# A change to a kernel

A Trainium2 kernel in Tile for eight cores. Each change is traced through the code before it is run; then its result is given, and at the end why.

## The inputs

From the reference program:

~~~python
kernel_name = 'mk_macaron_d1_jaxref_r8_9120e1'
_drawn_inputs = setup_float32
def setup_float32(seed: int=0):
    np.random.seed(seed)
    _w = jnp.asarray
    def _L0_attn_setup():
        import jax, jax.numpy as jnp
        import numpy as np
        import math
        NUM_HEADS = 16
        ROPE_BASE = 10000.0
        def _rope_cos_sin(seq_len, head_dim, dtype):
            half = head_dim // 2
            inv_freq = 1.0 / ROPE_BASE ** (jnp.arange(0, head_dim, 2, dtype=jnp.float32) / head_dim)
            t = jnp.arange(seq_len, dtype=jnp.float32)
            freqs = jnp.einsum('i,j->ij', t, inv_freq)
            cos = jnp.cos(freqs).astype(dtype)[None, None]
            sin = jnp.sin(freqs).astype(dtype)[None, None]
            return (cos, sin)
        def _apply_rope(x, cos, sin):
            half = x.shape[-1] // 2
            x1, x2 = (x[..., :half], x[..., half:])
            return jnp.concatenate([x1 * cos - x2 * sin, x2 * cos + x1 * sin], axis=-1)
        key = jax.random.key(0)
        ks = jax.random.split(key, 5)
        B, S, H = (2, 256, 256)
        scale = 1.0 / math.sqrt(H)
        return {'hidden_states': jax.random.normal(ks[0], (B, S, H), dtype=jnp.float32), 'Wq': jax.random.normal(ks[1], (H, H), dtype=jnp.float32) * scale, 'Wk': jax.random.normal(ks[2], (H, H), dtype=jnp.float32) * scale, 'Wv': jax.random.normal(ks[3], (H, H), dtype=jnp.float32) * scale, 'Wo': jax.random.normal(ks[4], (H, H), dtype=jnp.float32) * scale}
    _L0_attn_in = _L0_attn_setup()
    def _L0_ffn_setup():
        import jax, jax.numpy as jnp
        import numpy as np
        B, S, D = (2, 128, 256)
        E, F, TOP_K = (8, 176, 2)
        key = jax.random.key(0)
        k1, k2, k3, k4, k5 = jax.random.split(key, 5)
        scale = 0.02
        return {'hidden_states': jax.random.normal(k1, (B, S, D), jnp.float32), 'gate_w': jax.random.normal(k2, (E, D), jnp.float32) * scale, 'w_gate': jax.random.normal(k3, (E, D, F), jnp.float32) * scale, 'w_up': jax.random.normal(k4, (E, D, F), jnp.float32) * scale, 'w_down': jax.random.normal(k5, (E, F, D), jnp.float32) * scale}
    _L0_ffn_in = _L0_ffn_setup()
    _d = {'L0_attn_hidden_states': _L0_attn_in['hidden_states'], 'L0_attn_Wq': _L0_attn_in['Wq'], 'L0_attn_Wk': _L0_attn_in['Wk'], 'L0_attn_Wv': _L0_attn_in['Wv'], 'L0_attn_Wo': _L0_attn_in['Wo'], 'L0_ffn_gate_w': _L0_ffn_in['gate_w'], 'L0_ffn_w_gate': _L0_ffn_in['w_gate'], 'L0_ffn_w_up': _L0_ffn_in['w_up'], 'L0_ffn_w_down': _L0_ffn_in['w_down']}
    _x0 = _d['L0_attn_hidden_states']
    _d['L0_attn_hidden_states'] = jax.random.normal(jax.random.fold_in(jax.random.key(0), 1), (4, 1024, 256), dtype=_x0.dtype)
    del _x0
    return _d
def setup_float32(seed=0):
    import zlib
    import numpy as np
    out = dict(_drawn_inputs(seed))
    spreads = {}
    factors = {'L0_ffn_gate_w': 6.682,
     'L0_ffn_w_gate': 5.861,
     'L0_ffn_w_up': 5.803,
     'L0_ffn_w_down': 5.792}
    for name, (base, spread) in spreads.items():
        noise = np.random.default_rng([zlib.crc32(name.encode()), seed]).standard_normal(out[name].shape)
        drawn = base * np.exp(spread * noise) if base else spread * noise
        out[name] = jnp.asarray(drawn.astype(out[name].dtype))
    for name, factor in factors.items():
        out[name] = (out[name] * factor).astype(out[name].dtype)
    return out
def setup_inputs():
    return {k: jnp.asarray(v).astype(jnp.bfloat16) for k, v in setup_float32(0).items()}
~~~

## The kernel

This version passes the check below.

~~~python
import ml_dtypes
import numpy as np
import concourse.bass as bass
from concourse import mybir
from concourse.libnrt import (
    PhysicalAddress,
    get_dma_mask_from_physical,
    logical_to_physical_core_id,
)
F32, BF16, F16 = mybir.dt.float32, mybir.dt.bfloat16, mybir.dt.float16
AF = mybir.ActivationFunctionType
ALU = mybir.AluOpType
AX = mybir.AxisListType
NODE = 128
P = 128
D = 256
E = 8
FF = 176
J = 11
HSC = 2.0**-6
def input_shard_spec():
    return {"L0_attn_hidden_states": (("core_a", "core_b"), None, None)}
def _tables():
    inv = 1.0 / 10000.0 ** (np.arange(0, 16, 2, dtype=np.float32) / np.float32(16))
    t = (2 * np.arange(512)[None, :] + np.arange(2)[:, None]).astype(np.float32)
    dim = np.arange(P) % 16
    ang = t[:, None, :] * inv[dim % 8].astype(np.float32)[None, :, None]
    sgn = np.where(dim < 8, -1.0, 1.0)[None, :, None]
    cs = np.stack([np.cos(ang), np.sin(ang) * sgn], 2)
    cs = cs.reshape(2, P, 2, 2, 256).transpose(0, 1, 3, 2, 4)
    return np.ascontiguousarray(cs.reshape(2, P, 1024)).astype(np.float16)
def _consts():
    k = np.arange(P)[:, None]
    q = np.arange(P)[None, :]
    return np.stack([k < q, k <= q]).astype(ml_dtypes.bfloat16)
def _head_parity():
    par = (np.arange(P) // 16) % 2
    return np.stack([par == 0, par == 1], 1).astype(np.float32)
def kernel(tc, ins, outs):
    nc = tc.nc
    out = outs[0]
    x_d = ins["L0_attn_hidden_states"]
    cs_d = nc.inline_tensor(_tables(), name="rope_cs")
    cn_d = nc.inline_tensor(_consts(), name="diag_consts")
    hp_d = nc.inline_tensor(_head_parity(), name="head_parity")
    pid = nc.sync.partition_id()
    par = pid % 2
    with (
        tc.sbuf_pool(name="per", bufs=1) as per,
        tc.sbuf_pool(name="tmp", bufs=3) as tmp,
        tc.sbuf_pool(name="ptp", bufs=4) as ptp,
        tc.psum_pool(name="pS", bufs=2) as pS,
        tc.psum_pool(name="pV", bufs=1) as pV,
        tc.psum_pool(name="pG", bufs=2) as pG,
        tc.psum_pool(name="pM", bufs=1) as pM,
    ):
        def T(shape, dt, name):
            return per.tile(shape, dt, name=name)
        gw = T([E, D], BF16, "gw")
        wgl = T([P, E, 2, FF], BF16, "wgl")
        wul = T([P, E, 2, FF], BF16, "wul")
        wd = T([P, J, D], BF16, "wd")
        wraw = T([P, 4, 2, D], BF16, "wraw")
        xs = T([P, 4, D], BF16, "xs")
        cs = T([P, 2, 512], F16, "cs")
        maskT = T([P, P], BF16, "maskT")
        hp = T([P, 2], F32, "hp")
        xv = x_d.rearrange("b (s p two) d -> two p (b s) d", p=P, two=2)
        nc.scalar.dma_start(out=gw[:], in_=ins["L0_ffn_gate_w"][:, :])
        nc.scalar.dma_start(out=wgl[:], in_=ins["L0_ffn_w_gate"].rearrange("e (p k) f -> p e k f", k=2))
        for hh in range(2):
            nc.sync.dma_start(out=xs[:, 2 * hh:2 * hh + 2, :], in_=xv[bass.ds(par, 1), :, 2 * hh:2 * hh + 2, :].rearrange("o p s d -> (o p) s d"))
        nc.sync.dma_start(out=wul[:], in_=ins["L0_ffn_w_up"].rearrange("e (p k) f -> p e k f", k=2))
        nc.sync.dma_start(out=wd[:], in_=ins["L0_ffn_w_down"].rearrange("e f d -> (e f) d").rearrange("(p j) d -> p j d", j=J))
        for i, n in ((1, "Wk"), (2, "Wv"), (0, "Wq"), (3, "Wo")):
            nc.sync.dma_start(out=wraw[:, i, :, :], in_=ins["L0_attn_" + n].rearrange("(a p) h -> p a h", p=P))
        nc.sync.dma_start(out=cs[:], in_=cs_d[bass.ds(par, 1), :, :].rearrange("o p (a c) -> (o p) a c", a=2))
        nc.sync.dma_start(out=maskT[:], in_=cn_d[bass.ds(par, 1), :, :].rearrange("o p c -> (o p) c"))
        nc.sync.dma_start(out=hp[:], in_=hp_d[:, :])
        warm = T([P, 512], BF16, "warm")
        nc.vector.memset(warm[:], 0.0)
        act0 = T([P, 8], F32, "act0")
        nc.scalar.activation(act0[:], warm[:, :8], AF.Silu)
        mhalf = T([P, 2], F32, "mhalf")
        nc.gpsimd.memset(mhalf[:], -0.5)
        idf = T([P, P], F32, "idf")
        nc.gpsimd.memset(idf[:], 0.0)
        nc.gpsimd.affine_select(idf[:], idf[:], pattern=[[-1, P]], compare_op=ALU.not_equal, fill=1.0, base=0, channel_multiplier=1)
        idh = T([P, P], F16, "idh")
        nc.vector.tensor_copy(idh[:], idf[:])
        idb = T([P, 2, P], BF16, "idb")
        nc.vector.tensor_copy(idb[:, 0, :], idf[:])
        sw = idb[:, 1, :].rearrange("p (h two d) -> p h two d", two=2, d=8)
        sf = idf[:].rearrange("p (h two d) -> p h two d", two=2, d=8)
        for t in range(2):
            nc.gpsimd.tensor_copy(sw[:, :, t, :], sf[:, :, 1 - t, :])
        ones2 = T([P, 2, 32], BF16, "ones2")
        nc.gpsimd.memset(ones2[:], 0.0)
        nc.gpsimd.memset(ones2[:, 0, 0:16], 1.0)
        nc.gpsimd.memset(ones2[:, 1, 16:32], 1.0)
        kvo = [T([P, 1536], F16, f"kvo{i}") for i in range(2)]
        kvt = [T([P, 1536], F16, f"kvt{i}") for i in range(2)]
        recv = [T([P, 8, n, D], BF16, f"recv{i}") for i, n in enumerate((2, 1, 1))]
        wT = T([P, 4, 2, 2, D], BF16, "wT")
        gT = T([P, 2, E], BF16, "gT")
        wg = T([P, 2, E, FF], BF16, "wg")
        wu = T([P, 2, E, FF], BF16, "wu")
        x1 = [T([P, 2, D], F32, f"x1_{i}") for i in range(2)]
        x2 = [T([P, 2, D], F32, f"x2_{i}") for i in range(2)]
        yb = [T([P, 2, D], BF16, f"yb_{i}") for i in range(2)]
        qz = [T([P, 2, 2, 256], F16, f"qz_{i}") for i in range(2)]
        ctxT = [T([P, 2, P], F16, f"ctx_{i}") for i in range(4)]
        uid = [0]
        done = set()
        LAG = 2
        def U(shape, dt, name):
            uid[0] += 1
            return per.tile(shape, dt, name=f"{name}_u{uid[0]}")
        def small(ps, shape, dt):
            return (pM if ps == "pm" else pV).tile(shape, dt, name=ps)
        def pair_T():
            pt = pV.tile([P, 2, E], BF16, name="pv")
            for k in range(2):
                nc.tensor.transpose(pt[:, k, :], gw[:, k:D:2], idb[:E, 0, :E])
            nc.vector.tensor_copy(gT[:], pt[:])
        def weights_T():
            for i in (1, 2, 0, 3):
                ns = 2 if i < 2 else 1
                for kh in range(2):
                    pt = pV.tile([P, 2, D], F32, name="pv")
                    for a in range(2):
                        nc.tensor.matmul(pt[:, :ns, a * P:(a + 1) * P], (wraw[:, i, a, kh:D:2] if i < 3 else wraw[:, i, a, kh * P:(kh + 1) * P]),
                                         idb[:, :ns, :], start=True, stop=True, skip_group_check=True)
                    nc.scalar.copy(wT[:, i, kh, :ns, :], pt[:, :ns, :])
                    yield
        def lnorm_T(src, ns, zT, ps):
            mv = U([P, ns, 2], F32, "mv")
            for s in range(ns):
                st = U([P, 6], F32, "bst")
                nc.vector.bn_stats(st[:], src[:, s, :])
                nc.vector.bn_aggr(mv[:, s, :], st[:])
            ve = U([P, ns], F32, "ve")
            nc.vector.tensor_scalar(ve[:], mv[:, :, 1], 1e-5, None, ALU.add)
            rs = U([P, ns], F32, "rs")
            nc.gpsimd.tensor_tensor(rs[:], ve[:], mhalf[:, :ns], ALU.pow)
            yield
            z = U([P, ns, D], F16, "z")
            pt = small(ps, [P, 2, ns * P], F16)
            for s in range(ns):
                nc.vector.tensor_scalar(z[:, s, :], src[:, s, :], mv[:, s, 0:1], rs[:, s:s + 1], ALU.subtract, ALU.mult)
                for k in range(2):
                    nc.tensor.transpose(pt[:, k, s * P:(s + 1) * P], z[:, s, k:D:2], idh[:])
            nc.scalar.copy(zT[:], pt[:])
            yield
        def ffn_in(src, ns, ps="pm"):
            st8 = {}
            n = ns * P
            zT = U([P, 2, n], F16, "zT")
            wb = U([P, n], F16, "wb")
            def steps():
                yield from lnorm_T(src, ns, zT, ps)
                lp = small(ps, [P, ns, E], F32)
                for s in range(ns):
                    for k in range(2):
                        nc.tensor.matmul(lp[:, s, :], zT[:, k, s * P:(s + 1) * P], gT[:, k, :], start=k == 0, stop=k == 1)
                lg = U([P, ns, E], F32, "lg")
                nc.vector.tensor_copy(lg[:], lp[:])
                mx = U([P, ns, 8], F32, "mx")
                for s in range(ns):
                    nc.vector.max(mx[:, s, :], lg[:, s, :])
                mid = U([P, ns], F32, "mid")
                nc.vector.tensor_tensor(mid[:], mx[:, :, 0], mx[:, :, 1], ALU.add)
                nc.vector.tensor_scalar(mid[:], mid[:], -0.5, None, ALU.mult)
                tw = U([P, ns, E], F32, "tw")
                em = U([P, ns, E], F32, "em")
                for s in range(ns):
                    nc.scalar.activation(tw[:, s, :], lg[:, s, :], AF.Tanh, bias=mid[:, s:s + 1])
                    nc.vector.tensor_scalar(em[:, s, :], lg[:, s, :], mx[:, s, 1:2], None, ALU.is_ge)
                yield
                wp = small(ps, [P, n], F32)
                for s in range(ns):
                    wrep = U([P, E, 16], F16, "wrep")
                    nc.vector.scalar_tensor_tensor(wrep[:], tw[:, s, :, None].broadcast_to([P, E, 16]), 1.0, em[:, s, :, None].broadcast_to([P, E, 16]), ALU.add, ALU.mult)
                    nc.tensor.matmul(wp[:, s * P:(s + 1) * P], wrep[:].rearrange("p e c -> p (e c)"), idh[:], start=True, stop=True)
                nc.scalar.copy(wb[:], wp[:])
                yield
            return zT, wb, steps()
        def ffn_out(src, dst, ns, zT, wb, plan, tag, silu, turn=(), lag=4):
            n = ns * P
            h = tmp.tile([P, J, n], F16, name="h", bufs=2)
            dp = None
            todo = []
            def down(j):
                nonlocal dp
                if dp is None:
                    dp = pM.tile([P, ns, D], F32, name="pm")
                for s in range(ns):
                    nc.tensor.matmul(dp[:, s, :], h[:, j, s * P:(s + 1) * P], wd[:, j, :], start=j == 0 and s == 0, stop=j == J - 1, skip_group_check=True)
            j0 = step = 0
            for which, nj in plan:
                nj = min(nj, J - j0)
                if nj == 0:
                    break
                if which == "st":
                    gu = pS.tile([P, 2 * 512 // (2 * n), 2, n], F32, name="st")
                else:
                    gu = pG.tile([P, 512 // (2 * n), 2, n], F32, name="gu")
                for jj in range(nj):
                    for i, w in enumerate((wg, wu)):
                        for k in range(2):
                            nc.tensor.matmul(gu[:, jj, i, :], w[:, k, :, :].rearrange("p e f -> p (e f)").rearrange("p (c j) -> p j c", j=J)[:, j0 + jj, :], zT[:, k, :], start=k == 0, stop=k == 1, skip_group_check=True)
                yield
                w_ = 512 if which == "st" else 256
                a = tmp.tile([P, w_], F32, name=f"aa{which}{tag}")[:, :nj * n].rearrange("p (a b) -> p a b", a=nj)
                b = tmp.tile([P, w_], F16, name=f"bb{which}{tag}")[:, :nj * n].rearrange("p (a b) -> p a b", a=nj)
                if silu:
                    nc.scalar.activation(a, gu[:, :nj, 0, :], AF.Silu)
                else:
                    t = tmp.tile([P, w_], F32, name=f"th{which}{tag}")[:, :nj * n].rearrange("p (a b) -> p a b", a=nj)
                    nc.scalar.activation(t, gu[:, :nj, 0, :], AF.Tanh, scale=0.5)
                    nc.vector.scalar_tensor_tensor(a, t, 1.0, gu[:, :nj, 0, :], ALU.add, ALU.mult)
                nc.vector.scalar_tensor_tensor(b, a, HSC, gu[:, :nj, 1, :], ALU.mult, ALU.mult)
                eng = nc.vector if step in turn else nc.gpsimd
                step += 1
                eng.tensor_tensor(h[:, j0:j0 + nj, :], b, wb[:, None, :].broadcast_to([P, nj, n]), ALU.mult)
                todo += range(j0, j0 + nj)
                while len(todo) > lag:
                    down(todo.pop(0))
                j0 += nj
                yield
            yield
            for j in todo:
                down(j)
            nc.vector.scalar_tensor_tensor(dst, dp[:], (0.25 if silu else 0.125) / HSC, src, ALU.mult, ALU.add)
            yield
        def rope(which, zT, hh, dst):
            ab = U([P, 2, 512], F16, "ab")
            raw = U([P, 2, 512], F16, "raw") if hh == 0 else None
            for m in range(2):
                qp = pG.tile([P, 512], F32, name="gu")
                for i in range(2):
                    for k in range(2):
                        nc.tensor.matmul(qp[:, i * 256:(i + 1) * 256], wT[:, which, k, i, m * P:(m + 1) * P], zT[:, k, :], start=k == 0, stop=k == 1, skip_group_check=True)
                if hh == 0:
                    nc.scalar.copy(raw[:, m, :], qp[:])
                nc.vector.tensor_tensor(ab[:, m, :], qp[:] if hh else raw[:, m, :], cs[:, hh, :], ALU.mult)
            nc.vector.tensor_tensor(dst, ab[:, :, :256], ab[:, :, 256:], ALU.add)
        def qkv(hh, ps="pm"):
            zT = U([P, 2, 256], F16, "z2T")
            yield from lnorm_T(x1[hh][:], 2, zT, ps)
            rope(1, zT, hh, kvo[hh][:, :512].rearrange("p (m c) -> p m c", m=2))
            yield
            vp = small(ps, [P, 2, D], F32)
            for s in range(2):
                for k in range(2):
                    nc.tensor.matmul(vp[:, s, :], zT[:, k, s * P:(s + 1) * P], wT[:, 2, k, 0, :], start=k == 0, stop=k == 1)
            vo = kvo[hh][:, 512:].rearrange("p (g c) -> p g c", c=64)
            vi = vp[:].rearrange("p s (r c) -> p (s r) c", c=32)
            for e in range(2):
                nc.scalar.copy(vo[:, :, e * 48:e * 48 + 16], vi[:, :, e * 16:e * 16 + 16])
            yield "kv"
            qf = U([P, 2, 256], F16, "qf")
            rope(0, zT, hh, qf[:])
            for e in range(2):
                nc.vector.tensor_scalar(qz[hh][:, :, e, :], qf[:], hp[:, e:e + 1], None, ALU.mult)
            yield
        def kT(kv, m, g, kb):
            off = m * 256 + (kb % 2) * P
            return kv[kb // 2][32 * g:32 * g + 32, off:off + P]
        def vS(kv, kb, h):
            off = 512 + (kb % 2) * 512 + h * 32
            return kv[kb // 2][:, off:off + 32]
        def attention(slots):
            units = []
            for s in slots:
                old = [(kv, kb) for kb in range(s) for kv in (kvo, kvt)]
                keys = {0: [(kvo, 0), (kvt, 0)], 1: old + [(kvo, 1), (kvt, 1)], 2: old + [(kvo, 2), (kvt, 2)], 3: [(kvo, 3), (kvt, 3)] + old}[s]
                units += [(s, i == 0, i == len(keys) - 1, *key) for i, key in enumerate(keys)]
            pvs = {}
            def scores(s, kv, kb, sp, pp):
                q0 = (s % 2) * P
                st = pS.tile([P, 2, 2, 2, P], F32, name="st")
                for m in range(2):
                    for e in range(2):
                        for b in range(2):
                            g = 2 * pp + b
                            nc.tensor.matmul(st[:, b, m, e, :], kT(kv, m, g, kb), qz[s // 2][32 * g:32 * g + 32, m, e, q0:q0 + P], start=True, stop=True, skip_group_check=True)
                half = sp[:, 2 * pp:2 * pp + 2, :, :, :]
                nc.scalar.activation(half.rearrange("p a b e q -> p (a b e q)"), st[:].rearrange("p a b e q -> p (a b e q)"), AF.Exp, scale=0.25)
                if kb == s:
                    dv = half.rearrange("p a b e q -> p (a b e) q")
                    if kv is kvo:
                        nc.gpsimd.affine_select(dv, dv, pattern=[[0, 8], [1, P]], compare_op=ALU.is_ge, fill=0.0, base=0, channel_multiplier=-1)
                    else:
                        nc.vector.tensor_tensor(dv, dv, maskT[:, None, :].broadcast_to([P, 8, P]), ALU.mult)
            def context(s, first, last, kv, kb, sp):
                if first:
                    pvs[s] = pV.tile([P, 2, 2, P], F32, name="pv")
                pv = pvs[s]
                for m in range(2):
                    for e in range(2):
                        for t in range(2):
                            for g in range(4):
                                lhs = vS(kv, kb, m * 8 + 2 * g + e) if t == 0 else ones2[:, e, :]
                                nc.tensor.matmul(pv[32 * g:32 * g + 32, m, t, :], lhs, sp[:, g, m, e, :],
                                                 start=first and m + e + t == 0, stop=last and m + e + t == 3, skip_group_check=True)
                if last:
                    rden = U([P, 2, P], F32, "rden")
                    nc.vector.reciprocal(rden[:], pv[:, :, 1, :])
                    nc.vector.tensor_tensor(ctxT[s][:], pv[:, :, 0, :], rden[:], ALU.mult)
                    done.add(s)
            sps = []
            for ui, (s, first, last, kv, kb) in enumerate(units):
                sp = ptp.tile([P, 4, 2, 2, P], BF16, name="sp")
                sps.append(sp)
                for pp in range(2):
                    scores(s, kv, kb, sp, pp)
                    if pp == 0:
                        yield
                if ui >= LAG:
                    context(*units[ui - LAG], sps[ui - LAG])
                yield
            for ui in range(max(0, len(units) - LAG), len(units)):
                context(*units[ui], sps[ui])
                yield
        def outproj(s0, ns):
            op = pM.tile([P, ns, D], F32, name="pm")
            for s in range(ns):
                for m in range(2):
                    nc.tensor.matmul(op[:, s, :], ctxT[s0 + s][:, m, :], wT[:, 3, m, 0, :], start=m == 0, stop=m == 1)
            sl = slice(s0 % 2, s0 % 2 + ns)
            nc.vector.tensor_tensor(x2[s0 // 2][:, sl, :], op[:], x1[s0 // 2][:, sl, :], ALU.add)
            yield
        def step(*gens):
            for g in gens:
                next(g, None)
        def until(s, a):
            while s not in done:
                next(a)
        def run(*gens):
            for g in gens:
                for _ in g:
                    pass
        def chain(*gens):
            for g in gens:
                yield from g
        def mix(a, na, b, nb):
            for i, _ in enumerate(a):
                if i % na == na - 1:
                    for _ in range(nb):
                        next(b, None)
        phys = [[logical_to_physical_core_id(l, n, trn_type="TRN2") for l in range(NODE)] for n in range(2)]
        with tc.collective(
            replica_groups=[list(range(8))], sems=6, shared_outs=[kvt[0][:], kvt[1][:], *[r[:] for r in recv]]
        ) as cc:
            def exchange(hh):
                for arm in tc.SwitchCoreId([mybir.EngineType.Pool], n=4 * NODE):
                    ph = phys[arm.node_id_4 & 1]
                    me = ph.index(arm.pa.phys)
                    dst = ph[me ^ 1]
                    pa = PhysicalAddress.from_phys(dst)
                    cc.remote_dma(kvt[hh][:], kvo[hh][:], remote_sem=cc.sems[hh], pid=pa.pnc, routing_id=pa.rid,
                                  dma_engine_mask=get_dma_mask_from_physical(arm.pa.phys, dst))
                cc.wait_inc(cc.sems[hh], 16, acquire=[kvt[hh][:]], expected_ns=3000)
            def send_out(i, s0, ns):
                y = yb[s0 // 2][:, s0 % 2:s0 % 2 + ns, :]
                for arm in tc.SwitchCoreId([mybir.EngineType.Pool], n=4 * NODE):
                    ph = phys[arm.node_id_4 & 1]
                    me = ph.index(arm.pa.phys)
                    r, base = me % 8, me - me % 8
                    dst = ph[base]
                    pa = PhysicalAddress.from_phys(dst)
                    if r:
                        cc.remote_dma(recv[i][:, r, :, :].rearrange("p s d -> p (s d)"), y.rearrange("p s d -> p (s d)"), remote_sem=cc.sems[2 + i],
                                      pid=pa.pnc, routing_id=pa.rid, dma_engine_mask=get_dma_mask_from_physical(arm.pa.phys, dst))
                    else:
                        total = sum(bin(get_dma_mask_from_physical(ph[base + q], dst)).count("1") for q in range(1, 8))
                        cc.wait_inc(cc.sems[2 + i], total, acquire=[recv[i][:]])
                ov = out.rearrange("b (s p two) d -> b two p s d", p=P, two=2)
                with tc.If(pid == 0):
                    for r in range(8):
                        src = y if r == 0 else recv[i][:, r, :, :]
                        nc.sync.dma_start(out=ov[r // 2, r % 2, :, s0:s0 + ns, :], in_=src)
            wps = pS.tile([P, 2, 512], F32, name="st")
            z0, w0, g0 = ffn_in(xs[:, 0:2, :], 2, "pv")
            z1, w1, g1 = ffn_in(xs[:, 2:4, :], 2, "pv")
            wt = weights_T()
            with tc.manual_schedule(engines={mybir.EngineType.PE, mybir.EngineType.Activation}):
                for i in range(12):
                    nc.tensor.matmul(wps[:, i % 2, :], warm[:, :P], warm[:], start=True, stop=True, skip_group_check=True)
                pair_T()
                step(g0)
                for w, wl in ((wg, wgl), (wu, wul)):
                    nc.vector.tensor_copy(w[:, 0, :, :], wl[:, :, 0, :])
                    nc.scalar.copy(w[:, 1, :, :], wl[:, :, 1, :])
                step(g0, g0)
                f0 = ffn_out(xs[:, 0:2, :], x1[0][:], 2, z0, w0, [("st", 2), ("gu", 1), ("gu", 1)] * 3, 0, True, (2, 5), 4)
                step(f0, g0, f0)
                step(f0, f0, g1, f0, f0)
                for i in range(2):
                    nc.gpsimd.memset(kvo[i][:, 512:], 0.0)
                step(f0, f0, g1)
                step(f0, f0, g1)
                step(f0, f0, wt, g1)
                step(f0, f0, wt, f0, f0, wt)
                f1 = ffn_out(xs[:, 2:4, :], x1[1][:], 2, z1, w1, [("st", 2)] * 6, 1, True, (2, 5), 3)
                step(wt, f1, wt, f1, wt)
                run(f0)
                q0 = qkv(0, "pv")
                step(q0, f1, wt, f1, wt)
                run(wt)
                step(q0, f1, f1)
                for tok in q0:
                    if tok == "kv":
                        break
                    step(f1, f1)
                exchange(0)
                step(f1)
                run(q0)
                a0 = attention((0, 1))
                step(f1, f1, f1, f1)
                step(a0, a0)
                run(f1)
                q1 = qkv(1)
                step(a0, a0)
                for tok in q1:
                    step(a0, a0)
                    if tok == "kv":
                        break
                exchange(1)
                mix(q1, 1, a0, 2)
                until(1, a0)
                run(a0)
                a1 = attention((2, 3))
                step(a1, a1)
                run(outproj(0, 2))
                step(a1, a1)
                z2, w2, g2 = ffn_in(x2[0][:], 2)
                mix(g2, 1, a1, 1)
                f2 = ffn_out(x2[0][:], yb[0][:], 2, z2, w2, [("gu", 1)] * 11, 0, False)
                for i in range(12):
                    step(f2, f2)
                    if i % 4 != 3:
                        step(a1)
                run(f2)
                until(2, a1)
                step(a1)
                run(outproj(2, 1))
                step(a1, a1)
                z3, w3, g3 = ffn_in(x2[1][:, 0:1, :], 1)
                mix(g3, 1, a1, 1)
                f3 = ffn_out(x2[1][:, 0:1, :], yb[1][:, 0:1, :], 1, z3, w3, [("gu", 2)] * 6, 1, False)
                mix(f3, 2, a1, 1)
                run(a1)
                nc.scalar.activation(act0[:], ctxT[3][:, 0, :8], AF.Silu)
                run(outproj(3, 1))
                z4, w4, g4 = ffn_in(x2[1][:, 1:2, :], 1)
                step(g4, g4, g4)
                f4 = ffn_out(x2[1][:, 1:2, :], yb[1][:, 1:2, :], 1, z4, w4, [("st", 4), ("gu", 2), ("gu", 2), ("st", 4)], 0, True, (1, 3), 12)
                step(f4)
                run(g4)
                run(f4)
            send_out(0, 0, 2)
            send_out(1, 2, 1)
            send_out(2, 3, 1)
~~~

## The check

Each version is built for the chip and then run in the instruction-level simulator with its race detector on. The run must end, and the outputs must be finite and agree with the reference within bounds. A version can fail by a data race, a semaphore race, a deadlock, NaN or inf, wrong values, a read of memory that it has not written, or a refusal by the build. The simulator fills memory that was never written with NaN and refuses most reads of bytes that still belong to an earlier tile. Tile gives a tile its slot at its first write; tiles of one tag take their slots in the order in which the code first writes them, while other ready work may be reordered; a deadlock over slots is found when the kernel is built. The race detector takes semaphore waits and drains, with what follows from them, as order. Queue order serves between TensorE's matmuls and transposes, except in the row-tile case below; on another engine it does not order a compute instruction's write after an earlier compute instruction's read, whatever the distance. It also counts as data races, when nothing orders them, two engines on one PSUM bank and 32-partition quadrant, reads included; two matmuls from different row tiles of one tiling mode into one bank and quadrant; and two Pool instructions in which different Q7 cores both read or both write the same 16 partitions, the cores being counted from each operand's start partition. A wait on an engine's compute instruction covers its earlier compute instructions. Most reads of SBUF or PSUM bytes last written under another tensor's name are refused, padding included.

## Change 1, to the kernel above

~~~diff
--- before.py
+++ after.py
@@ -71,9 +71,9 @@
         for hh in range(2):
             nc.sync.dma_start(out=xs[:, 2 * hh:2 * hh + 2, :], in_=xv[bass.ds(par, 1), :, 2 * hh:2 * hh + 2, :].rearrange("o p s d -> (o p) s d"))
         nc.sync.dma_start(out=wul[:], in_=ins["L0_ffn_w_up"].rearrange("e (p k) f -> p e k f", k=2))
-        nc.sync.dma_start(out=wd[:], in_=ins["L0_ffn_w_down"].rearrange("e f d -> (e f) d").rearrange("(p j) d -> p j d", j=J))
         for i, n in ((1, "Wk"), (2, "Wv"), (0, "Wq"), (3, "Wo")):
             nc.sync.dma_start(out=wraw[:, i, :, :], in_=ins["L0_attn_" + n].rearrange("(a p) h -> p a h", p=P))
+        nc.sync.dma_start(out=wd[:], in_=ins["L0_ffn_w_down"].rearrange("e f d -> (e f) d").rearrange("(p j) d -> p j d", j=J))
         nc.sync.dma_start(out=cs[:], in_=cs_d[bass.ds(par, 1), :, :].rearrange("o p (a c) -> (o p) a c", a=2))
         nc.sync.dma_start(out=maskT[:], in_=cn_d[bass.ds(par, 1), :, :].rearrange("o p c -> (o p) c"))
         nc.sync.dma_start(out=hp[:], in_=hp_d[:, :])
@@ -117,7 +117,7 @@
             uid[0] += 1
             return per.tile(shape, dt, name=f"{name}_u{uid[0]}")
         def small(ps, shape, dt):
-            return (pM if ps == "pm" else pV).tile(shape, dt, name=ps)
+            return {"pm": pM, "pv": pV, "gu": pG}[ps].tile(shape, dt, name=ps)
         def pair_T():
             pt = pV.tile([P, 2, E], BF16, name="pv")
             for k in range(2):
@@ -127,7 +127,7 @@
             for i in (1, 2, 0, 3):
                 ns = 2 if i < 2 else 1
                 for kh in range(2):
-                    pt = pV.tile([P, 2, D], F32, name="pv")
+                    pt = small(("pm", "pv")[kh], [P, 2, D], F32)
                     for a in range(2):
                         nc.tensor.matmul(pt[:, :ns, a * P:(a + 1) * P], (wraw[:, i, a, kh:D:2] if i < 3 else wraw[:, i, a, kh * P:(kh + 1) * P]),
                                          idb[:, :ns, :], start=True, stop=True, skip_group_check=True)
@@ -306,8 +306,10 @@
                                                  start=first and m + e + t == 0, stop=last and m + e + t == 3, skip_group_check=True)
                 if last:
                     rden = U([P, 2, P], F32, "rden")
-                    nc.vector.reciprocal(rden[:], pv[:, :, 1, :])
-                    nc.vector.tensor_tensor(ctxT[s][:], pv[:, :, 0, :], rden[:], ALU.mult)
+                    pvs_ = U([P, 2, 2, P], F32, "pvs")
+                    nc.vector.tensor_copy(pvs_[:], pv[:])
+                    nc.vector.reciprocal(rden[:], pvs_[:, :, 1, :])
+                    nc.vector.tensor_tensor(ctxT[s][:], pvs_[:, :, 0, :], rden[:], ALU.mult)
                     done.add(s)
             sps = []
             for ui, (s, first, last, kv, kb) in enumerate(units):
@@ -323,8 +325,8 @@
             for ui in range(max(0, len(units) - LAG), len(units)):
                 context(*units[ui], sps[ui])
                 yield
-        def outproj(s0, ns):
-            op = pM.tile([P, ns, D], F32, name="pm")
+        def outproj(s0, ns, ps="pm"):
+            op = small(ps, [P, ns, D], F32)
             for s in range(ns):
                 for m in range(2):
                     nc.tensor.matmul(op[:, s, :], ctxT[s0 + s][:, m, :], wT[:, 3, m, 0, :], start=m == 0, stop=m == 1)
@@ -381,81 +383,108 @@
                     for r in range(8):
                         src = y if r == 0 else recv[i][:, r, :, :]
                         nc.sync.dma_start(out=ov[r // 2, r % 2, :, s0:s0 + ns, :], in_=src)
+            def fs(f, n=1):
+                step(*[f] * (2 * n))
             wps = pS.tile([P, 2, 512], F32, name="st")
             z0, w0, g0 = ffn_in(xs[:, 0:2, :], 2, "pv")
             z1, w1, g1 = ffn_in(xs[:, 2:4, :], 2, "pv")
             wt = weights_T()
             with tc.manual_schedule(engines={mybir.EngineType.PE, mybir.EngineType.Activation}):
-                for i in range(12):
+                for i in range(10):
                     nc.tensor.matmul(wps[:, i % 2, :], warm[:, :P], warm[:], start=True, stop=True, skip_group_check=True)
                 pair_T()
                 step(g0)
-                for w, wl in ((wg, wgl), (wu, wul)):
-                    nc.vector.tensor_copy(w[:, 0, :, :], wl[:, :, 0, :])
-                    nc.scalar.copy(w[:, 1, :, :], wl[:, :, 1, :])
+                nc.vector.tensor_copy(wg[:, 0, :, :], wgl[:, :, 0, :])
+                nc.vector.tensor_copy(wg[:, 1, :, :], wgl[:, :, 1, :])
+                nc.vector.tensor_copy(wu[:, 0, :, :], wul[:, :, 0, :])
+                nc.scalar.copy(wu[:, 1, :, :], wul[:, :, 1, :])
                 step(g0, g0)
                 f0 = ffn_out(xs[:, 0:2, :], x1[0][:], 2, z0, w0, [("st", 2), ("gu", 1), ("gu", 1)] * 3, 0, True, (2, 5), 4)
-                step(f0, g0, f0)
-                step(f0, f0, g1, f0, f0)
+                step(wt, wt, f0, g0, f0, wt, wt)
+                fs(f0)
+                step(wt, wt)
+                step(wt, wt)
+                run(wt)
+                fs(f0)
                 for i in range(2):
                     nc.gpsimd.memset(kvo[i][:, 512:], 0.0)
-                step(f0, f0, g1)
-                step(f0, f0, g1)
-                step(f0, f0, wt, g1)
-                step(f0, f0, wt, f0, f0, wt)
+                for i in range(4):
+                    step(g1)
+                    fs(f0)
+                fs(f0)
                 f1 = ffn_out(xs[:, 2:4, :], x1[1][:], 2, z1, w1, [("st", 2)] * 6, 1, True, (2, 5), 3)
-                step(wt, f1, wt, f1, wt)
+                q0 = qkv(0, "pv")
+                step(f1)
                 run(f0)
-                q0 = qkv(0, "pv")
-                step(q0, f1, wt, f1, wt)
-                run(wt)
-                step(q0, f1, f1)
-                for tok in q0:
-                    if tok == "kv":
-                        break
-                    step(f1, f1)
+                step(f1, q0)
+                fs(f1)
+                step(q0)
+                fs(f1)
+                step(q0, f1)
+                step(q0)
                 exchange(0)
                 step(f1)
                 run(q0)
-                a0 = attention((0, 1))
-                step(f1, f1, f1, f1)
-                step(a0, a0)
+                fs(f1, 2)
+                at = attention((0, 1, 2, 3))
+                q1 = qkv(1)
+                def A(n):
+                    step(*[at] * n)
+                A(2)
                 run(f1)
-                q1 = qkv(1)
-                step(a0, a0)
-                for tok in q1:
-                    step(a0, a0)
-                    if tok == "kv":
-                        break
+                step(q1)
+                A(3)
+                step(q1)
+                A(2)
+                step(q1)
+                A(1)
+                step(q1)
                 exchange(1)
-                mix(q1, 1, a0, 2)
-                until(1, a0)
-                run(a0)
-                a1 = attention((2, 3))
-                step(a1, a1)
+                A(1)
+                run(q1)
+                A(9)
                 run(outproj(0, 2))
-                step(a1, a1)
                 z2, w2, g2 = ffn_in(x2[0][:], 2)
-                mix(g2, 1, a1, 1)
-                f2 = ffn_out(x2[0][:], yb[0][:], 2, z2, w2, [("gu", 1)] * 11, 0, False)
-                for i in range(12):
-                    step(f2, f2)
-                    if i % 4 != 3:
-                        step(a1)
+                step(g2)
+                A(2)
+                step(g2)
+                A(1)
+                step(g2)
+                f2 = ffn_out(x2[0][:], yb[0][:], 2, z2, w2, [("gu", 1)] * 11, 0, False, (), 3)
+                step(f2)
+                A(1)
+                step(g2, f2)
+                for i in range(7):
+                    A(1)
+                    fs(f2)
+                A(1)
+                run(outproj(2, 1, "gu"))
+                z3, w3, g3 = ffn_in(x2[1][:, 0:1, :], 1, "gu")
+                step(g3)
+                A(1)
+                fs(f2)
+                A(1)
+                step(g3)
+                fs(f2)
+                A(1)
+                step(g3)
+                fs(f2)
+                A(1)
+                run(g3)
                 run(f2)
-                until(2, a1)
-                step(a1)
-                run(outproj(2, 1))
-                step(a1, a1)
-                z3, w3, g3 = ffn_in(x2[1][:, 0:1, :], 1)
-                mix(g3, 1, a1, 1)
+                A(1)
                 f3 = ffn_out(x2[1][:, 0:1, :], yb[1][:, 0:1, :], 1, z3, w3, [("gu", 2)] * 6, 1, False)
-                mix(f3, 2, a1, 1)
-                run(a1)
+                for i in range(3):
+                    A(1)
+                    fs(f3)
+                run(at)
+                fs(f3)
+                run(outproj(3, 1, "pv"))
+                z4, w4, g4 = ffn_in(x2[1][:, 1:2, :], 1, "pv")
+                step(g4)
+                run(f3)
                 nc.scalar.activation(act0[:], ctxT[3][:, 0, :8], AF.Silu)
-                run(outproj(3, 1))
-                z4, w4, g4 = ffn_in(x2[1][:, 1:2, :], 1)
-                step(g4, g4, g4)
+                step(g4, g4)
                 f4 = ffn_out(x2[1][:, 1:2, :], yb[1][:, 1:2, :], 1, z4, w4, [("st", 4), ("gu", 2), ("gu", 2), ("st", 4)], 0, True, (1, 3), 12)
                 step(f4)
                 run(g4)
~~~

### Trace

1. The diff, hunk by hunk.
 - Input queue: the `wd` load moves behind the four `wraw` loads.
 - `small` gains "gu" (pool pG, 2 buffers).
 - `weights_T` alternates its tile between tags "pm" and "pv".
 - `context`'s ending copies `pv` to a new SBUF tile `pvs_`, then takes the reciprocal and product from it.
 - `outproj` takes a tag.
 - The main sequence is rewritten: 10 warm matmuls instead of 12, the `wg`/`wu` copies reassigned, one `attention((0, 1, 2, 3))`, fixed step counts, and "gu"/"pv" tags for the late `ffn_in` and `outproj` calls.

2. The `wd` load. Its destination and source are unchanged. It is read only in `down`, and Tile tracks that dependency across the DMA. This closes.

3. PSUM space. "st" is [P,2,2,2,P] F32 = 4096 B, two banks, times 2 buffers = 4. pV has 1, pG 2 and pM 1, eight in all. The new "gu" tiles are [P,1,256] F32 (1 KiB), [P,2,128] F16, [P,1,8] F32 and [P,128] F32, each at most 2 KiB. The "pm" tile of `weights_T` is 2 KiB. No pool grows.

4. SBUF space. The growth is four `pvs_` tiles of 2*2*128*4 = 2048 B, 8192 B in all.
 - The named `per` tiles come to about 93,000 B: `recv` 16384, `wgl`, `wul`, `wd`, `wg` and `wu` 5632 each, `kvo`+`kvt` 12288, `wT` 8192 and the rest.
 - The U tiles come to about 45,000 B: `z` 6144, `zT` 6144, `ab` 8192, `raw` 4096, `qf` 2048, `rden` 4096, `pvs_` 8192 and small ones.
 - tmp is `h` 11264 plus the `aa`/`bb`/`th` tiles 33792 = 45056. ptp is 4*4096 = 16384.
 - The total is near 199,500 B. The Trainium skill's SBUF page gives about 208 KiB usable, 212,992 B. The margin of some 13 KB is above the close band, so the kernel fits.

5. Does `weights_T` on "pm" clash with `dp` of f0, also "pm" with one buffer? f0 has lag 4 and plan 2,1,1,2,1,1,2,1. `todo` is 2, 3, 4 after three chunks, and the first `down` comes in chunk 4 with 6. `step(wt, wt, f0, g0, f0, wt, wt)` runs four wt trips and chunk 1, `fs(f0)` chunk 2, and two `step(wt, wt)` the last four of 4*2 = 8 trips. `run(wt)` ends it before chunk 3. All "pm" tiles of wt are read by `nc.scalar.copy` in the trip that writes them, so `dp` comes after. On "pv", g0's `lp` is read into `lg` in its third trip, before wt's first, and `wp` opens and closes in g0's fourth. No tile is left open across another.

6. Is `wb` of f0 written before its use? g0 has had 1+2 trips; the fourth stands between f0's first half and its second, which reads `wb`. The gate weights are copied before f0's first matmul, and `wg[:, 1]` on Vector is a legal SBUF copy. This closes.

7. g1 and f0's end. The loop of four gives g1 its four trips and f0 chunks 4 to 7; the further `fs(f0)` does chunk 8, j reaching 11. `step(f1)` issues chunk 1 into "st" from the finished `z1`. `run(f0)` then drains the downs and writes `x1[0]`. q0's first trip comes after that.

8. q0 and f1 on the single-buffer tags. f1's lag 3 opens its `dp` in chunk 2, after `run(f0)` released "pm". q0 uses "pv" and "gu". Its trips are stats, zT, rope K, V. The four `q0` calls before `exchange(0)` therefore end exactly at `yield "kv"`, so `kvo[0]` is fully written: K by rope, V by the scalar copies over the Pool memset. `run(q0)` writes `qz[0]`. `fs(f1, 2)` completes six chunks, and `run(f1)` frees "pm" before q1's zT trip needs it.

9. Attention count. Units: s=0 has 0-1, s=1 has 2-5, s=2 has 6-11, s=3 has 12-19. Trip 2u+1 is the first half of unit u, 2u+2 the second half with `context(u-2)`; two more trips flush, 42 in all.
 - The trips reach 2, 5, 7, 8, with q1 steps between; q1's fourth ends at "kv", then `exchange(1)`.
 - Trip 9 follows, then `run(q1)` writes `qz[1]`. `A(9)` reaches 18. Unit 6, the first to read `qz[1]`, starts at trip 13. Keys in `kvo[1]` are first read by unit 10, trip 21.

10. Is `ctxT[1]` ready for `outproj(0, 2)`? Unit 5 gets its context at trip 16, and 18 have run. "pm" is free there, since q1's `vp` was drained in its V trip.

11. Is `ctxT[2]` ready for `outproj(2, 1, "gu")`? `A(2)`, `A(1)`, `A(1)` reach 22, seven loop trips 29, the next 30. Context 11 is in trip 28. Ready. `x2[1][:,0]` then exists for g3.

12. "pv" during attention: `pvs[0]` closes in context 1 (trip 8), `pvs[1]` spans contexts 2-5, `pvs[2]` 6-11, `pvs[3]` 12-19. Between them no other "pv" tile is made: q1 and g2 use "pm", g3 "gu". `outproj(3, 1, "pv")` and g4 follow `run(at)`. A one-buffer cycle would need an interleaved tile, and there is none.

13. "pm" and "gu" late. f2 has lag 3 with one j per chunk, so its `dp` opens at chunk 4, after g2's fourth trip. The loop gives chunks 2-8 and three later `fs(f2)` chunks 9-11; `run(f2)` drains. f3's `dp` opens later still, f4's after `run(f3)`. Each "gu" tile of f2, f3, g3 and outproj is read out in the call that writes it, except f2's first, held across one attention trip and a "pm" trip. Two buffers suffice.

14. The in-order PE and Activation streams: could PE stall on a slot whose reader needs a later PE instruction? By steps 5 to 13 each previous tile's last access precedes the new tile's first write in code. `sp` has four buffers and three live. For `h`, f2 takes the slot f0 left, f3 the one f1 left, f4 the one f2 left. No cycle forms. A Pool wait in `exchange` needs only the peer's `kvo`, whose producers precede the same wait.

15. `pvs_`: the single `tensor_copy` reads all of `pv[:, :, :, :]`. For m, t and four g, each quadrant column has been written by units of that s. PSUM to SBUF on Vector is legal, and the product has two SBUF inputs both starting at partition 0, so no quadrant mismatch arises. The same-engine reads after the copy need waits, as the VectorE page says; Tile generates them.

16. Accumulation bits. In "gu", `lp` closes its two-matmul group before another starts, and a transpose overwrites. Each open sum (`dp`, `pv`) keeps a bank to itself, so no other `start` clears its bits.

17. Row tiles: `scores` gives each bank of an "st" tile one g. A reused slot follows the Exp read of the earlier tile, so tiles with other g are ordered by that release.

18. The ending: f3 gets chunks 1-4 with `fs`, the rest in `run(f3)`, writing `yb[1][:,0]`. g4 has 1+2 trips, `step(f4)`, then `run(g4)` writes `wb` before f4's second half. `send_out` is unchanged.

19. Weighing: no fault was found. The riskiest new access is `weights_T` sharing "pm" with f0's `dp`; it closes at `run(wt)`, ahead of chunk 4. Next is `outproj(2, 1, "gu")`, closed by trip 28 before 30. The forecast is a pass.

Verdict before the run: it passes the check (chance of passing: 89 in 100).

### Result

The version passed the check.

## Why change 1 passed

A near version deadlocked:

~~~text
concourse.bass_interp.DeadlockException: Deadlock detected!
Tile pm_3134 (needed by I-3135, InstMatmult from kernel.py::332) is waiting for a slot of tag 'pm' (without tag= or offset=, a tile's tag is its name) of pool 'pM' (bufs=1); all of that tag's slots are held by pm_2991.
If the tiles on a line above must be live at the same time, raise bufs= for their tag or give some of them another tag.
Core 0, ins I-3136, InstMatmult from kernel.py::332 deadlocked waiting for instruction I-3135, InstMatmult from kernel.py::332 to start in instruction I-3136
[cut]
~~~

From that version to this one:

~~~diff
--- before.py
+++ after.py
@@ -480,6 +480,6 @@
                 run(at)
                 fs(f3)
-                run(outproj(3, 1))
-                z4, w4, g4 = ffn_in(x2[1][:, 1:2, :], 1)
+                run(outproj(3, 1, "pv"))
+                z4, w4, g4 = ffn_in(x2[1][:, 1:2, :], 1, "pv")
                 step(g4)
                 run(f3)
~~~

The place most easily broken is `run(outproj(3, 1, "pv"))`, placed between `fs(f3)` and `run(f3)`. f3 takes `("gu", 2)` chunks with `lag=4`. Its list holds 2, 4, then 6 entries, so the third chunk opens `dp`, the only "pm" slot. After four chunks, four of eleven `j` have been summed. The other seven, and the read that frees `dp`, come in `run(f3)`.

The near version wrote `run(outproj(3, 1))`, which asks for "pm" there. Its message says pm_3134 waits on a slot held by pm_2991. By the hunk header `+325,8`, line 332 is the matmul of `outproj`, so pm_3134 is its `op`, and I-3135 and I-3136 are its two matmuls. The last "pm" tile opened before it is f3's `dp`, so pm_2991 is that tile. Under `tc.manual_schedule` PE keeps the written order, so f3's later matmuls stand behind the one that waits. The deciding rule comes from the code (`bufs=1`, order) and the message.

With "pv" the slot is free. `run(at)` has ended the last context, whose `nc.vector.tensor_copy(pvs_[:], pv[:])` is the last read of that tile, and no "pv" tile is made in between. Putting g4 on "pv" was likely not needed: its first trip makes no PSUM tile, and the next follow `run(f3)`. That variant was not run.

On a chip. No chip run of this version is shown, and a pass in the simulator leaves that open.

The trace in hindsight. The forecast was right. Step 12 decided it: `outproj(3, 1, "pv")` and g4 come after `run(at)`, when the one "pv" slot is free. Steps 13 and 18 imply that f3's `dp` is open then, though neither states it, and step 19 ranked `weights_T` as riskier.

Step 14 is false in "A Pool wait in `exchange`": `cc.wait_inc` there executes nothing and holds no engine; later accesses of `kvt[hh]` on this core wait for the 16.

The other counts recompute: 42 trips, context 11 in trip 28, about 199,500 B. The pass settles the doubts over space and slots for the simulator. No step rested on left-out lines.

To carry over. When a call is moved between trips of a generator that holds a single-buffer PSUM sum, count from its plan and lag whether that sum is already open. If it is, check that the moved call uses another tag whose last read precedes it.
